# A change to a kernel

A Trainium2 kernel in raw Bass. Each change is traced through the code before it is run; then its result is given, and at the end why.

## The inputs

The reference program's inputs, by name, type and shape:

~~~text
x: float32 [4, 1024, 256]
ctx_1024: float32 [4, 77, 256]
mask_BxSxS2_bk1: bool [4, 1024, 77]
L0_attn_Wq: float32 [256, 256]
L0_attn_bq: float32 [256]
L0_attn_Wk: float32 [256, 256]
L0_attn_bk: float32 [256]
L0_attn_Wv: float32 [256, 256]
L0_attn_bv: float32 [256]
L0_attn_Wo: float32 [256, 256]
L0_attn_bo: float32 [256]
L0_attn_W_cross: float32 [16, 16, 16]
L0_attn_shift_weights: float32 [16, 8]
L0_attn_gate: float32 [16]
L0_xattn_Wq: float32 [256, 256]
L0_xattn_Wk: float32 [256, 256]
L0_xattn_Wv: float32 [256, 256]
L0_xattn_Wo: float32 [256, 256]
L0_ffn_w_gate: int32 [768, 256]
L0_ffn_w_up: int32 [768, 256]
L0_ffn_w_down: int32 [256, 768]
~~~

## The kernel

This version passes the check below. Parts that the changes do not touch are left out, as marked.

~~~python
from contextlib import ExitStack
import concourse.bass as bass
from concourse import mybir
F32 = mybir.dt.float32
F32R = mybir.dt.float32r
BF16 = mybir.dt.bfloat16
I32 = mybir.dt.int32
U8 = mybir.dt.uint8
ALU = mybir.AluOpType
ACT = mybir.ActivationFunctionType
AX = mybir.AxisListType.X
P = 128
NEG = -1.0e30
EPS = 1e-5
HG = 4
# ... lines 16 to 18 left out
def need(eng, semaphore, count):
    if count > 0:
        eng.wait_ge(semaphore, count)
def program(nc, x, ctx_t, mask_t, Wq, bq, Wk_t, bk, Wv_t, bv, Wo_t, bo, W_cross, shift_w, gate,
            xWq, xWk, xWv, xWo, gate_t, up_t, down_t, out):
    B, S, D = x.shape
    S2 = ctx_t.shape[2]
    H, HD = W_cross.shape[0], W_cross.shape[1]
    MS = shift_w.shape[1]
    HID = gate_t.shape[1]
    KT = D // P
    HT = HID // P
    CH = 512
    J = CH // P
    G = B * H // HG
    GB = H // HG
    HP = P // HD
    SK = 80
# ... lines 37 to 39 left out
    VW = 2 * HD
    VC = HD + 1
    NKT = S // P
    NB = 3
    SCALE = float(HD) ** -0.5
    WSCALE = 1.0 / 127.0
    NCH = B * S // CH
    DT = S * H // P
    assert (D, HD, S, S2 <= SK, HG * VW, NCH) == (256, 16, 1024, True, P, 2 * B)
    def dram(name, shape, dt):
        return nc.dram_tensor(name, shape, dt, kind="Internal").ap()
    qk3 = dram("qk3", (2, B, KT, 3, P, S), BF16)
    vs = dram("vs", (G, P, NKT, VC * HG), F32)
    rd3 = dram("rd3", (B, 3, H, S), BF16)
    xq3 = dram("xq3", (B, KT, 3, P, S), BF16)
    xk3 = dram("xk3", (KT, 3, P, B * SK), BF16)
    xrd3 = dram("xrd3", (B, 3, H, S), BF16)
    xv = x.rearrange("b (h j p) d -> (b h) p j d", j=J, p=P)
    ov = out.rearrange("b (h j p) d -> (b h) p j d", j=J, p=P)
    root = ExitStack()
    with root:
        side = ["left"]
        def sb(scope, name, shape, dt=F32):
            return scope.enter_context(nc.sbuf_tensor(name, shape, dt, side=side[0]))
        def sem(name):
            return root.enter_context(nc.semaphore(name))
        def sems(name, n):
            return [sem(f"{name}{i}") for i in range(n)]
        bank = [root.enter_context(nc.psum_tensor(f"bank{i}", [P, 512], F32)) for i in range(8)]
# ... lines 69 to 74 left out
        ident = sb(root, "ident", [P, P])
# ... lines 76 to 88 left out
        vx = sb(root, "vx", [SK, B, H, VC])
# ... lines 90 to 104 left out
        def cut_products(dst, terms):
            n = 0
            for a, b in terms:
                for i, j in ((0, 0), (0, 1), (1, 0)):
                    mm = nc.tensor.matmul(dst, a[:, i], b[:, j], start=(n == 0), stop=(n == 3 * len(terms) - 1))
                    n += 1
            return mm
# ... lines 112 to 139 left out
        xnt = sb(qkv, "a_xnt", [P, 2, 2, KT, CH], F32R)
        parts = sb(qkv, "a_parts", [P, 2, 4, 3, CH], BF16)
        rest = sb(qkv, "a_rest", [P, 4, CH])
# ... lines 143 to 145 left out
        ctx = sb(qkv, "ctx", [P, KT, B * S2])
        kp = sb(qkv, "kp", [P, KT, 3, B, SK], BF16)
        kr = sb(qkv, "kr", [P, KT, B, S2])
# ... lines 149 to 193 left out
        def qkv_sync(sp):
            sp.dma_start(xres[:, 0], xv[0]).then_inc(ldx[0], 16)
            for t in range(KT):
                hs = slice(t * HP, (t + 1) * HP)
# ... lines 198 to 200 left out
            for t in range(KT):
                hs = slice(t * HP, (t + 1) * HP)
# ... lines 203 to 217 left out
            def chunk(c):
                b, u = c // 2, c % 2
                for n in range(4):
                    sp.wait_ge(s_lo, 4 * c + n + 1)
                    sp.dma_start(qk3[1 - n // KT, b, n % KT, :, :, u * CH:(u + 1) * CH].rearrange("c p s -> p c s"),
# ... lines 223 to 239 left out
            for u in range(2):
                sp.wait_ge(so[u], 64 * B)
                sp.wait_ge(vo[u], 16 * B)
            sp.wait_ge(ko, 16 * KT)
            sp.wait_ge(s_later, 16 * 4)
        AHEAD_AT = {(NCH - 3, 0): 2, (NCH - 3, 1): 2, (NCH - 2, 0): 2, (NCH - 2, 1): 2, (NCH - 1, 0): 2, (NCH - 1, 1): 1}
        N_AHEAD = sum(AHEAD_AT.values())
        def ahead(c, w):
            at = sum(AHEAD_AT[k] for k in AHEAD_AT if k < (c, w))
            return range(at, at + AHEAD_AT.get((c, w), 0))
# ... lines 250 to 256 left out
        def qkv_gpsimd(g):
            nc.gpsimd.memset(blk[:], 1.0).then_inc(s_g, 1)
            nc.gpsimd.memset(tau[:], 0.0).then_inc(s_g, 1)
            nc.gpsimd.memset(ident[:], 0.0).then_inc(s_g, 1)
# ... lines 261 to 268 left out
            nc.gpsimd.affine_select(out=ident[:], in_=ident[:], compare_op=ALU.not_equal, fill=1.0,
# ... lines 270 to 297 left out
            for h in range(HG):
                nc.gpsimd.tensor_copy(tri_q[:, h, :], trif[:, 0, :]).then_inc(s_con, 1)
                nc.gpsimd.tensor_copy(tri_k[:, h, :], trif[:, 1, :]).then_inc(s_con, 1)
                nc.gpsimd.tensor_scalar(negid[:, h, :], ident[0:MR, 0:SK], NEG, None, ALU.mult).then_inc(s_con, 1)
            nc.gpsimd.tensor_copy(identb[:], ident[:]).then_inc(s_con, 1)
# ... lines 303 to 323 left out
        def qkv_vector(v):
# ... lines 325 to 378 left out
            for o in range(KT):
                ps = bank[CTXK[o]][:, 0:B * S2].rearrange("p (b s) -> p b s", b=B)
# ... lines 381 to 411 left out
        def qkv_scalar(a):
# ... lines 413 to 420 left out
            def normalise1(c):
# ... lines 422 to 424 left out
                for j in range(J):
                    nc.scalar.activation(xn[:, u, j], xres[:, c, j], ACT.Identity, scale=rstd[:, u, j:j + 1],
# ... lines 427 to 429 left out
            nc.scalar.activation(wk[:, 0], n_k[:], ACT.Identity).then_inc(s_wh, 1)
            a.wait_ge(s_wv, 32)
            nc.scalar.activation(wv[:, 0], n_v[:], ACT.Identity).then_inc(s_wh, 1)
            def turned(c):
                need(a, s_vm, 2 * (c - 1))
                for k in range(KT):
                    a.wait_ge(s_tr, KT * c + k + 1)
                    nc.scalar.activation(xnt[:, c % 2, 0, k], bank[TB[k]][:], ACT.Identity).then_inc(s_xh, 1)
            turned(0)
            a.wait_ge(s_con, 3)
            for o in range(KT):
                a.wait_ge(s_cx, o + 1)
                nc.scalar.activation(kp[:, o, 2, :, 0:S2],
                                     bank[CTXK[o]][:, 0:B * S2].rearrange("p (b s) -> p b s", b=B),
                                     ACT.Identity).then_inc(s_kh, 1)
            for i in range(2):
                a.wait_ge(s_cx, KT + i + 1)
                nc.scalar.activation(vx[0:S2, 2 * i:2 * i + 2, :, 0:HD],
                                     bank[CTXV[i]][0:S2, :].rearrange("p (b h d) -> p b h d", b=2, h=H),
                                     ACT.Identity).then_inc(s_vx, 1)
            a.wait_ge(s_fold, 2)
            nc.scalar.activation(qkb[:, 1, :], FOLDB, ACT.Identity).then_inc(s_a, 1)
            for k in range(KT):
                nc.scalar.activation(wq[:, 0, k], bank[FOLD[k]][:, 0:D], ACT.Identity).then_inc(s_wqh, 1)
            normalise1(1)
            def high(c, n):
                a.wait_ge(s_qk, 4 * c + n + 1)
                nc.scalar.activation(parts[:, c % 2, n, part_at(n, 0)], bank[QKB[n]][:], ACT.Identity,
                                     bias=qkb[:, n // KT, n % KT:n % KT + 1]).then_inc(s_hi, 1)
            def middle(c, n):
                a.wait_ge(s_r, 4 * c + n + 1)
                nc.scalar.activation(parts[:, c % 2, n, part_at(n, 1)], rest[:, n], ACT.Identity).then_inc(s_m, 1)
            a.wait_ge(s_a, 2)
            for c in range(NCH):
# ... lines 464 to 467 left out
                if c + 1 < NCH:
                    turned(c + 1)
# ... lines 470 to 476 left out
        def qkv_tensor(t):
            def turn(c):
                t.wait_ge(s_xn, J * (c + 1))
                if c > NCH - 2:
                    t.wait_ge(s_mxe, ahead(c - 2, 1).stop)
                for k in range(KT):
                    need(t, s_xt, KT * (c - 1) + k + 1)
                    for j in range(J):
                        m = nc.tensor.transpose(bank[TB[k]][:, j * P:(j + 1) * P],
                                                xn[:, c % 2, j, k * P:(k + 1) * P], ident[:])
                    m.then_inc(s_tr, 1)
            def values(c, w):
# ... lines 489 to 491 left out
                for i in range(2):
                    tok = slice((2 * w + i) * P, (2 * w + i + 1) * P)
# ... lines 494 to 497 left out
            turn(0)
            t.wait_ge(s_ctx, 16 * 3)
            for o in range(KT):
                for k in range(KT):
                    m = nc.tensor.matmul(bank[CTXK[o]][:, 0:B * S2], xwk[:, k, o * P:(o + 1) * P], ctx[:, k],
# ... lines 503 to 525 left out
            for c in range(NCH):
                t.wait_ge(s_xt, KT * (c + 1))
                for n in range(4):
# ... lines 529 to 536 left out
                    if n == 1 and c + 1 < NCH:
                        turn(c + 1)
# ... lines 539 to 544 left out
        def self_plan():
# ... lines 546 to 553 left out
            for half in range(2):
                for kt in range(4 * half + 4):
# ... lines 556 to 561 left out
                    sets.append((half, kt, first, len(st_units), kt == 0, kt == 4 * half + 3, q0, n, hb))
# ... lines 563 to 570 left out
        ring.append(("t", 1))
        NMX = len(ring)
        NPS, LAG, LATE = 16, 3, 3
        MXB, STB, PVB = (0, 1, 2), (3, 4, 5), (6, 7)
# ... lines 575 to 577 left out
        plan, at = [], 0
        for u in range(NST):
            plan.append(("s", u, 0))
            plan += [("p", s, -1) for s in range(len(sets)) if joint_end[s] - 1 == NST + u - LAG]
            plan += [("p", s, 0) for s in range(len(sets)) if joint_end[s] - 1 == u - LAG]
            if u == LATE:
                plan.append(("r", NMX - 1, 0))
            upto = max(0, u - LATE + 1) * (NMX - 1) // (NST - LATE)
            plan += [("r", n, 1) for n in range(at, upto)]
            at = upto
        side[0] = "right"
        stq, stk, va = [], [], []
        def place_self(scope, n):
            for i in range(len(stq), len(stq) + n):
                stq.append(sb(scope, f"stq{i}", [P, 2, HG, 512], BF16))
                stk.append(sb(scope, f"stk{i}", [P, HG, S], BF16))
                va.append(sb(scope, f"va{i}", [P, NKT, VC, HG]))
# ... lines 595 to 615 left out
        NOUT = 16 * (HG + 1)
        def load_self(eng, g):
# ... lines 618 to 622 left out
            heads = slice(HG * (i % 2), HG * (i % 2 + 1))
# ... lines 624 to 633 left out
        def self_sync(sp):
# ... lines 635 to 649 left out
            for g in range(G):
                maxima(g, 1)
                if g:
                    store(g - 1)
                    if g + NB - 1 < G:
                        sp.wait_ge(s_pv, g * NST)
                        load_self(sp, g + NB - 1)
                if g + 1 < G:
# ... lines 658 to 663 left out
            store(G - 1)
# ... lines 665 to 672 left out
        def self_vector(v, some):
# ... lines 674 to 701 left out
            for g in range(G):
                item(g, NMX - 1)
                if g + 1 < G:
# ... lines 705 to 710 left out
        def self_scalar(a):
            def outputs(g, c):
                if c == 0:
                    need(a, us[g % 2], NOUT * (g // 2))
                a.wait_ge(s_pv, g * NST + half_end[c])
                nc.scalar.activation(u_out[:, g % 2, c * 512:(c + 1) * 512], bank[PVB[c]][:],
                                     ACT.Identity).then_inc(s_u, 1)
            for i in range(2, NB):
                load_self(a, i)
            for g in range(G):
# ... lines 721 to 730 left out
            outputs(G - 1, 1)
        def self_tensor(t, some):
            def maxima(g, n):
# ... lines 734 to 745 left out
                for h in range(hb):
                    mm = nc.tensor.matmul(dst[:, h * w:(h + 1) * w],
# ... lines 748 to 750 left out
                if diag:
                    mm = nc.tensor.matmul(dst[:, 0:hb * w].rearrange("p (h w) -> p h w", h=hb)[:, :, w - P:w],
                                          identb[:], tri_q[:, 0:hb], start=False, stop=True, skip_group_check=True)
                mm.then_inc(s_mxf, 1)
            def scores(g, u):
# ... lines 756 to 763 left out
                for h in range(hb):
                    mm = nc.tensor.matmul(dst[:, h * n:(h + 1) * n],
                                          stk[i][0:RM, h0 + h, kt * P:(kt + 1) * P], stq[i][0:RM, half, h0 + h, q0:q0 + n],
                                          start=(h == 0), stop=not diag, skip_group_check=True)
                if diag:
                    mm = nc.tensor.matmul(dst[:, 0:hb * n].rearrange("p (h n) -> p h n", h=hb)[:, :, 0:P],
                                          identb[:], tri_k[:, 0:hb], start=False, stop=True, skip_group_check=True)
                mm.then_inc(s_st, 1)
            def products(g, s):
                half, kt, first, end, fresh, last, q0, n, hb = sets[s]
# ... lines 774 to 776 left out
                for h in range(HG):
                    mm = nc.tensor.matmul(bank[PVB[half]][h * VW:h * VW + VC, q0:512], va[g % NB][:, kt, :, h],
                                          prob[:, (g * NST + first + h // hb) % NPS, (h % hb) * n:(h % hb + 1) * n],
                                          start=fresh, stop=last)
                mm.then_inc(s_pv, end - first)
# ... lines 782 to 787 left out
            for g in range(G):
                for what, which, ahead in plan:
                    if g == G - 1 and what == "s" and which in EARLY:
                        if which == min(EARLY):
                            t.wait_ge(s_mxe, G * NMX)
# ... lines 793 to 797 left out
                    elif what == "r" and g + ahead < G:
                        maxima(g + ahead, which)
            for s in range(len(sets)):
                if joint_end[s] - 1 > NST - 1 - LAG:
                    products(G - 1, s)
# ... lines 803 to 821 left out
        OB, QB, BB, EB = (0, 1), (4, 5), (6, 7), 2
        TB2 = (2, 3)
# ... lines 824 to 830 left out
        def shares(v, b):
            for w in range(2):
                v.wait_ge(us[w], NOUT * 2 * (b + 1))
# ... lines 834 to 844 left out
        def spread(t, c, k):
# ... lines 846 to 849 left out
            nc.tensor.matmul(bank[EB if c < N_EARLY else BB[k]][:], sel[:, k], rd[:, b, u * CH:(u + 1) * CH],
                             start=True, stop=True).then_inc(s_bc, 1)
        def quotients(v, c, k):
            b, u = c // 2, c % 2
            v.wait_ge(s_bc, KT * c + k + 1)
            o = oall[:, b, k, u * CH:(u + 1) * CH]
            nc.vector.tensor_tensor(o, bank[EB if c < N_EARLY else BB[k]][:], o, ALU.mult).then_inc(s_on, 1)
        def project2(t, c):
            t.wait_ge(s_on, KT * (c + 1))
            for w in range(2):
                need(t, s_x1, 2 * (c - 1) + w + 1)
                for i in range(2):
                    for k in range(KT):
                        mm = nc.tensor.matmul(bank[OB[w]][:, i * D:(i + 1) * D],
                                              oall[:, c // 2, k, (c % 2) * CH + (2 * w + i) * P:(c % 2) * CH + (2 * w + i + 1) * P], wo[:, k],
                                              start=(k == 0), stop=(k == KT - 1))
                mm.then_inc(s_pj, 1)
        def sums2(v, c):
            u = c % 3
            v.wait_ge(s_xb, J * (c + 1))
            for w in range(2):
                v.wait_ge(s_pj, 2 * c + w + 1)
                x_ = xres[:, c, 2 * w:2 * w + 2].rearrange("p j d -> p (j d)")
                nc.vector.tensor_tensor(x_, bank[OB[w]][:], x_, ALU.add).then_inc(s_x1, 1)
# ... lines 874 to 884 left out
        def early(at, fn):
            self_early[at] = fn
# ... lines 887 to 902 left out
        def mid_sync(sp):
            def store_queries(c, n):
                b, u = c // 2, c % 2
                sp.wait_ge(cs_lo, KT * c + n + 1)
                sp.dma_start(xq3[b, n, :, :, u * CH:(u + 1) * CH].rearrange("c p s -> p c s"),
                             cparts[:, u, n]).then_inc(cso[u], 16)
            load_keys(sp)
            for c in range(NCH):
                for n in range(KT):
                    store_queries(c, n)
                if c == 0:
                    store_shares(sp, B - 1)
                    load_shares(sp, B - 1)
# ... lines 916 to 920 left out
            for w in range(2):
                sp.wait_ge(cso[w], 16 * KT * B)
# ... lines 923 to 934 left out
        def mid_vector(v):
# ... lines 936 to 943 left out
            for c in range(NCH):
# ... lines 945 to 953 left out
                if c == 0:
                    shares(v, B - 1)
        def mid_scalar(a):
            def normalise(c):
                a.wait_ge(cs_nm, c + 1)
                need(a, cs_tr, KT * (c - 1))
                for j in range(J):
                    nc.scalar.activation(cxn[:, c % 2, j], xres[:, c, j], ACT.Identity,
                                         scale=crstd[:, c % 3, j:j + 1],
                                         bias=cneg[:, c % 3, j:j + 1]).then_inc(cs_xn, 1)
            def turned(c):
                need(a, cs_q, KT * (c - 1))
                for k in range(KT):
                    a.wait_ge(cs_tr, KT * c + k + 1)
                    nc.scalar.activation(cxnt[:, c % 2, k], bank[TB2[k]][:], ACT.Identity).then_inc(cs_xt, 1)
            def middle(c, n):
                a.wait_ge(cs_r, KT * c + n + 1)
                nc.scalar.activation(cparts[:, c % 2, n, 1], crest[:, n], ACT.Identity).then_inc(cs_m, 1)
            normalise(0)
            normalise(1)
            turned(0)
            for c in range(NCH):
                need(a, cso[c % 2], 16 * KT * (c // 2))
                for n in range(KT):
                    a.wait_ge(cs_q, KT * c + n + 1)
                    nc.scalar.activation(cparts[:, c % 2, n, 0], bank[QB[n]][:], ACT.Identity, scale=SCALE).then_inc(cs_hi, 1)
                    if c == NCH - 1 and n == 0:
                        send_maxima3(a, 0, 0)
                if c + 1 < NCH:
                    turned(c + 1)
# ... lines 984 to 996 left out
        def mid_tensor(t):
            def turn(c):
                t.wait_ge(cs_xn, J * (c + 1))
                for k in range(KT):
                    need(t, cs_xt, KT * (c - 1) + k + 1)
                    for j in range(J):
                        mm = nc.tensor.transpose(bank[TB2[k]][:, j * P:(j + 1) * P],
                                                 cxn[:, c % 2, j, k * P:(k + 1) * P], ident[:])
                    mm.then_inc(cs_tr, 1)
            project2(t, 2)
            turn(0)
            t.wait_ge(s_u, 2 * G)
            for k in range(KT):
                spread(t, 3, k)
            for c in range(NCH):
                t.wait_ge(cs_xt, KT * (c + 1))
                for n in range(KT):
                    need(t, cs_r, KT * (c - 1) + n + 1)
                    for k in range(KT):
                        mm = nc.tensor.matmul(bank[QB[n]][:], xwq[:, k, n * P:(n + 1) * P], cxnt[:, c % 2, k],
                                              start=(k == 0), stop=(k == KT - 1))
                    mm.then_inc(cs_q, 1)
                    lead_tensor(t, c, n)
                if c + 4 < NCH:
                    for k in range(KT):
                        spread(t, c + 4, k)
                if c + 1 < NCH:
                    turn(c + 1)
                lead_tensor(t, c, KT)
                if c + 3 < NCH:
                    project2(t, c + 3)
            t.wait_ge(cs_xt, KT * NCH)
        NST2, NPS2, LAG2, AHEAD, LATE2 = 2 * HG, 8, 3, 2, 2
        def cross_items(g):
            todo = [[] for u in range(NST2)]
# ... lines 1032 to 1041 stand in the diff
                for n, item in enumerate(ring):
                    todo[n * NST2 // len(ring)].append(item)
                return todo
            if g + AHEAD - 1 < G:
                todo[LATE2].append(("t", g + AHEAD - 1, 1))
            if g + AHEAD < G:
                ring = maxima_of(g + AHEAD)
                for n, item in enumerate(ring):
                    todo[LATE2 + n * (NST2 - LATE2) // len(ring)].append(item)
            return todo
        NMX_G = 9
        def maxima_of(g):
            return [("m", g, m) for m in range(6)] + [("t", g, 0)] + [("m", g, m) for m in range(6, 8)]
        lead2 = maxima_of(0) + [("t", 0, 1)]
        steps2 = [cross_items(g) for g in range(G)]
        order2 = lead2 + [item for step in steps2 for due in step for item in due]
        place2 = {item: n for n, item in enumerate(order2)}
        NMX2 = len(order2)
        N_LATE = NCH - 2
        plan2 = []
        for u in range(NST2):
            plan2.append(("s", u, 0))
            plan2 += [("p", half, -1) for half in range(2) if HG * (half + 1) - 1 == NST2 + u - LAG2]
            plan2 += [("p", half, 0) for half in range(2) if HG * (half + 1) - 1 == u - LAG2]
            plan2.append(("r", u, 0))
        XMXB, XPVB = (0, 1, 6), (2, 7)
        LEAD_AT = {(NCH - 3, KT): 3, (NCH - 2, 0): 1, (NCH - 2, 1): 2, (NCH - 2, KT): 3}
        def lead_range(c, n):
            at = sum(LEAD_AT[k] for k in sorted(LEAD_AT) if k < (c, n))
            return range(at, at + LEAD_AT.get((c, n), 0))
# ... lines 1072 to 1078 left out
        xs_mxe = sem("d_mxe")
# ... lines 1080 to 1084 left out
        xs_pv = sem("d_pv")
        xs_u = sem("d_u")
        xus = sems("d_us", 2)
        s_iw = sems("d_iw", 3)
        NPC, PW = 4, KT * HID // 4
        s_ff = sem("d_ff")
        s_fl = sem("d_fl")
        def load_keys(sp):
            sp.wait_ge(s_u, 2 * G)
# ... lines 1094 to 1099 left out
        def load_later(sp):
            sp.wait_ge(s_pad, 2)
            sp.dma_start(mk[S2:MR].rearrange("p b s -> p (b s)").rearrange("p (n s) -> p n s", s=512),
                         ones[S2:MR, None, :].to_broadcast([MR - S2, B * S // 512, 512])).then_inc(xs_set, 16)
            sp.dma_start(xstk[R:RM].rearrange("p h b s -> p (h b s)").rearrange("p (n s) -> p n s", s=512),
                         minus[:, None, :].to_broadcast([2, H * B * SK // 512, 512])).then_inc(xs_set, 16)
        def load_weight(sp, n):
            if n == 2:
                sp.wait_ge(s_fl, NPC)
            src = (gate_t, up_t, down_t)[n]
            sp.dma_start(iw[:, n % 2].rearrange("p (t n) -> p t n", n=src.shape[1]),
# ... lines 1111 to 1113 left out
        def ffn_weight_high(a, x):
            n, j = x // NPC, x % NPC
            a.wait_ge(s_iw[n], 16)
            i = iw[:, n % 2, j * PW:(j + 1) * PW]
            nc.scalar.activation(i.bitcast(F32), i, ACT.Identity, scale=WSCALE).then_inc(s_ff, 1)
            a.wait_ge(s_ff, 2 * x + 1)
            nc.scalar.activation(piece((wg, wu, wd)[n][:, 0], j), i.bitcast(F32), ACT.Identity).then_inc(s_ff, 1)
        def ffn_weight_low(g, x):
            n, j = x // NPC, x % NPC
            w = (wg, wu, wd)[n]
            g.wait_ge(s_ff, 2 * x + 2)
            nc.gpsimd.tensor_tensor(piece(w[:, 1], j), iw[:, n % 2, j * PW:(j + 1) * PW].bitcast(F32),
                                    piece(w[:, 0], j).bitcast(F32), ALU.subtract).then_inc(s_fl, 1)
        def masks(a):
            a.wait_ge(s_mu, 16)
            nc.scalar.activation(mk[0:S2], mku[0:S2], ACT.Identity).then_inc(s_mk, 1)
# ... lines 1130 to 1137 left out
        def send_maxima3(eng, g, c):
            eng.wait_ge(xs_mxe, place2["t", g, c] + 1)
            eng.dma_start(xstq[g % GB][R:RM, c].rearrange("a h q -> a (h q)"),
                          xmrow[:, g % 2, c]).then_inc(xmd[g % 2][c], 16)
        def cross_sync(sp):
            def maxima(g, c):
                send_maxima3(sp, g, c)
            for g in range(G):
                b, i = g // GB - 1, g % GB
                if g + GB - 1 < G:
# ... lines 1148 to 1151 left out
                if g + 1 < G:
# ... lines 1153 to 1157 left out
                if g + AHEAD < G:
# ... lines 1159 to 1163 left out
            store_sums3(sp, G - 1)
        def cross_gpsimd(g):
            for x in range(3 * NPC):
                ffn_weight_low(g, x)
            power3(g, 0)
        def cross_vector(v, some):
            def item(N):
# ... lines 1171 to 1173 left out
                if kind == "t":
                    nc.vector.tensor_copy(xmrow[:, g % 2, m], src[0:32, 0:P // 2].bitcast(BF16)).then_inc(xs_mxe, 1)
                elif kind == "s":
                    o = sums_of(g, m)
                    nc.vector.tensor_tensor(o, src[:], o, ALU.mult).then_inc(xs_mxe, 1)
                elif kind == "o":
                    x_ = xres[:, g, 2 * m:2 * m + 2].rearrange("p j d -> p (j d)")
                    nc.vector.tensor_tensor(x_, src[:], x_, ALU.add).then_inc(xs_mxe, 1)
                else:
                    half, r = m // 4, m % 4
                    nc.vector.tensor_reduce(xpm[:, half, :, r], src[:, 0:HG * SK].rearrange("p (h w) -> p h w", h=HG),
                                            AX, ALU.max).then_inc(xs_mxe, 1)
                    if r == 3:
                        v.wait_ge(xs_mxe, N + 1)
# ... lines 1188 to 1196 left out
            for g in range(G):
# ... lines 1198 to 1200 left out
                for u, due in enumerate(steps2[g]):
                    if b >= 0 and i == 1 and u == 4:
                        shares3(v, b)
                    for _ in due:
                        item(N)
                        N += 1
                if g == G - 3:
                    moments3(v, 0)
                if g == G - 2:
                    normalise3(v, 0)
        def cross_scalar(a):
            def outputs(g, c):
                if c == 0:
                    need(a, xus[g % 2], NOUT * (g // 2))
                a.wait_ge(xs_pv, g * NST2 + HG * (c + 1))
                nc.scalar.activation(xu[:, g % 2, c * 512:(c + 1) * 512], bank[XPVB[c]][:],
                                     ACT.Identity).then_inc(xs_u, 1)
            for g in range(G):
                for u in range(NST2):
                    U = g * NST2 + u
                    a.wait_ge(xs_st, U + 1)
                    need(a, xs_pv, U + 1 - NPS2)
                    nc.scalar.activation(xprob[:, U % NPS2], bank[STB[U % NSB]][0:SK, :], ACT.Exp).then_inc(xs_ex, 1)
                    if u == NST2 - 1:
                        outputs(g, 0)
                    if g and u == LAG2:
                        outputs(g - 1, 1)
                    if u == NST2 - 2 and 1 <= g <= 3 * NPC:
# ... lines 1229 to 1234 stand in the diff
                kind, g, m = order2[N]
                i, b = g % GB, g // GB
                dst = bank[XMXB[N % NMB]]
                if kind == "m" and m == 0:
                    t.wait_ge(xld[i], 32 * len(Q_RUNS) * (b + 1))
                need(t, xs_mxe, N + 1 - NMB)
                if kind == "s":
                    t.wait_ge(s_rl2, 16 * (g // 2 + 1))
                    nc.tensor.matmul(dst[:], sel[:, m], shares_of(g), start=True, stop=True).then_inc(xs_mxf, 1)
                    return
                if kind == "o":
                    t.wait_ge(xs_mxe, place2["s", g, KT - 1] + 1)
                    project3(dst, g, m).then_inc(xs_mxf, 1)
                    return
                if kind == "t":
                    t.wait_ge(xs_mt, 2 * g + m + 1)
                    nc.tensor.transpose(dst[0:32, 0:P // 2].bitcast(BF16),
                                        xmt[:, m].rearrange("p t m -> p (t m)"), identb[:]).then_inc(xs_mxf, 1)
                    return
                for h in range(HG):
                    nc.tensor.matmul(dst[:, h * SK:(h + 1) * SK], xstq[i][0:R, m // 4, h, m % 4 * P:(m % 4 + 1) * P],
                                     xstk[0:R, i * HG + h, b], start=(h == 0), stop=False, skip_group_check=True)
                nc.tensor.matmul(dst[:, 0:HG * SK], mk[:, b, m * P:(m + 1) * P], negid[:].rearrange("k h l -> k (h l)"),
                                 start=False, stop=True, skip_group_check=True).then_inc(xs_mxf, 1)
            def scores(g, u):
# ... lines 1260 to 1267 left out
                q = slice(half * 512, half * 512 + 512)
                at = (i * HG + h) * B * SK + b * SK
                cols = min(P, H * B * SK - at)
                nc.tensor.matmul(dst[0:cols, :], xstk[:].rearrange("p h b s -> p (h b s)")[0:RM, at:at + cols],
# ... lines 1272 to 1274 left out
            def products(g, half):
                i, b = g % GB, g // GB
                need(t, xs_u, 2 * g + half - 1)
                t.wait_ge(xs_ex, g * NST2 + HG * (half + 1))
                for h in range(HG):
                    mm = nc.tensor.matmul(bank[XPVB[half]][h * VW:h * VW + VC, :], vx[:, b, i * HG + h],
                                          xprob[:, (g * NST2 + half * HG + h) % NPS2], start=True, stop=True)
                mm.then_inc(xs_pv, HG)
            if some:
                if some[0] == 0:
                    t.wait_ge(s_kx, 16 * KT * len(K_RUNS))
                    t.wait_ge(s_mk, 1)
                    t.wait_ge(xs_set, 32)
                    t.wait_ge(s_x1, 2 * NCH)
                    t.wait_ge(s_on, KT * NCH)
                for N in some:
                    item(N)
                return
            N = len(lead2)
            for g in range(G):
                for what, which, ahead in plan2:
                    if what == "s":
                        scores(g, which)
                    elif what == "p" and g + ahead >= 0:
                        products(g + ahead, which)
                    elif what == "r":
# ... lines 1301 to 1306 stand in the diff
        s_rd2 = sem("e_rd")
        s_rs2 = sem("e_rs")
        s_rl2 = sem("e_rl")
        es_bc = sem("e_bc")
        es_on = sem("e_on")
        es_op = sem("e_op")
        es_x2 = sem("e_x2_")
        es_sum = sem("e_sum")
        es_pow = sem("e_pow")
        es_xn = sem("e_xn_")
        es_tr = sem("e_tr")
        es_xh = sem("e_xh")
        es_xt = sem("e_xt")
        es_gu = sem("e_gu")
        es_sg = sem("e_sg_")
        es_h = sem("e_h")
        es_hh = sem("e_hh")
        es_hl = sem("e_hl")
        es_y = sem("e_y")
        es_yo = sem("e_yo_")
        yd = sems("e_yd", 2)
        def store_sums3(sp, g):
            b, i = g // GB, g % GB
            if i == 0 and b >= 2:
                sp.wait_ge(xs_mxe, place2["o", 2 * (b - 2) + 1, 1] + 1)
            sp.wait_ge(xs_u, 2 * g + 2)
            for h in range(HG):
                row = HD * (HG * (i % 2) + h)
                sp.dma_start(oall2[row:row + HD, b % 2, i // 2],
                             xu[h * VW:h * VW + HD, g % 2]).then_inc(xus[g % 2], 16)
            rows = S // DT * HG
            sp.dma_start(den2[rows * i:rows * (i + 1), b % 2],
                         xu[HD:P:VW, g % 2].rearrange("a (c t) -> a c t", t=DT)).then_inc(xus[g % 2], 16)
# ... lines 1340 to 1345 left out
        def shares3(v, b):
            for w in range(2):
                v.wait_ge(xus[w], NOUT * 2 * (b + 1))
            need(v, s_rs2, 16 * (b - 1))
            n, q = 5 * b, b % 2
            nc.vector.reciprocal(den2[:, q], den2[:, q]).then_inc(s_rd2, 1)
            for part in range(2):
                v.wait_ge(s_rd2, n + 2 * part + 1)
                nc.vector.tensor_copy(xr3[:, q, part], den2[:, q]).then_inc(s_rd2, 1)
                v.wait_ge(s_rd2, n + 2 * part + 2)
                if part == 0:
                    nc.vector.tensor_tensor(den2[:, q], den2[:, q], xr3[:, q, 0], ALU.subtract).then_inc(s_rd2, 1)
                else:
                    nc.vector.tensor_tensor(xr3[:, q, 2], den2[:, q], xr3[:, q, 1], ALU.subtract).then_inc(s_rd2, 1)
        def sums_of(c, k):
            return oall2[:, c // 2 % 2, k, c % 2 * CH:(c % 2 + 1) * CH]
        def shares_of(c):
            return rd2[:, c // 2 % 2, c % 2 * CH:(c % 2 + 1) * CH]
        def project3(dst, c, w):
            for i in range(2):
                for k in range(KT):
                    mm = nc.tensor.matmul(dst[:, i * D:(i + 1) * D], sums_of(c, k)[:, (2 * w + i) * P:(2 * w + i + 1) * P],
                                          xwo[:, k], start=(k == 0), stop=(k == KT - 1))
            return mm
        def power3(g, c):
            g.wait_ge(es_sum, NSUM * (c + 1))
            need(g, es_xn, J * (c - 1))
            nc.gpsimd.tensor_tensor(erstd[:, c % 2], eve[:, c % 2], mhalf[:], ALU.pow).then_inc(es_pow, 1)
        def moments3(v, c):
            if c < N_LATE:
                v.wait_ge(xs_mxe, place2["o", c, 1] + 1)
            else:
                v.wait_ge(es_x2, 2 * (c - N_LATE) + 2)
            moments(v, es_sum, c, xres[:, c], estat[:, c % 2], emom[:, c % 2], eve[:, c % 2])
        def normalise3(v, c):
            u = c % 2
            v.wait_ge(es_pow, c + 1)
            need(v, es_tr, KT * (c - 1))
            for j in range(J):
# ... lines 1385 to 1398 stand in the diff
                nc.gpsimd.tensor_tensor(ht[:, c % 2, 1, h], hf[:, h % 2], ht[:, c % 2, 0, h].bitcast(F32),
                                        ALU.subtract).then_inc(es_hl, 1)
            hidden_low(0, 0)
            hidden_low(0, 1)
            for c in range(NCH):
                more = c + 1 < NCH
                if more:
                    power3(g, c + 1)
                hidden_low(c, 2)
                hidden_low(c, 3)
                hidden_low(c, 4)
                hidden_low(c, 5)
                if more:
                    hidden_low(c + 1, 0)
                    hidden_low(c + 1, 1)
        def ffn_vector(v):
            def hidden(c, h):
                if h == 0:
                    need(v, es_y, 2 * (c - 1))
                v.wait_ge(es_sg, HT * c + h + 1)
                need(v, es_hl, HT * c + h - 1)
                nc.vector.tensor_tensor(hf[:, h % 2], bank[5 + 2 * (h % 2)][:], sg[:, h % 2], ALU.mult).then_inc(es_h, 1)
                v.wait_ge(es_h, HT * c + h + 1)
                nc.vector.tensor_copy(ht[:, c % 2, 0, h], hf[:, h % 2]).then_inc(es_hh, 1)
# ... lines 1423 to 1429 stand in the diff
                    v.wait_ge(es_bc, KT * x + k + 1)
                    o = sums_of(N_LATE + x, k)
                    nc.vector.tensor_tensor(o, bank[TB2[k]][:], o, ALU.mult).then_inc(es_on, 1)
            def sums3(x):
                for w in range(2):
                    v.wait_ge(es_op, 2 * x + w + 1)
                    x_ = xres[:, N_LATE + x, 2 * w:2 * w + 2].rearrange("p j d -> p (j d)")
                    nc.vector.tensor_tensor(x_, bank[OB[w]][:], x_, ALU.add).then_inc(es_x2, 1)
            turned_low(0)
            hidden(0, 0)
            hidden(0, 1)
            for c in range(NCH):
                more = c + 1 < NCH
                if c in LATE_AT:
                    quotients3(c - 1)
                if more:
                    moments3(v, c + 1)
                hidden(c, 2)
# ... lines 1448 to 1461 stand in the diff
                need(v, yd[c % 2], 16 * (c // 2))
                if c == 0:
                    for w in range(2):
                        v.wait_ge(xus[w], NOUT * (G // 2))
                for w in range(2):
                    v.wait_ge(es_y, 2 * c + w + 1)
                    nc.vector.tensor_tensor(yo[:, c % 2, 2 * w:2 * w + 2].rearrange("p j d -> p (j d)"), bank[OB[w]][:],
# ... lines 1469 to 1484 stand in the diff
                more = c + 1 < NCH
# ... lines 1486 to 1505 stand in the diff
                need(t, es_h, HT * c + h - 1)
                for w_, o in ((wg, 4), (wu, 5)):
                    mm = cut_products(bank[o + 2 * (h % 2)][:],
                                      [(w_[:, :, k, h * P:(h + 1) * P], exnt[:, c % 2, :, k]) for k in range(KT)])
                mm.then_inc(es_gu, 1)
            def spread3(x):
                t.wait_ge(s_rl2, 16 * B)
                for k in range(KT):
                    nc.tensor.matmul(bank[TB2[k]][:], sel[:, k], shares_of(N_LATE + x), start=True, stop=True).then_inc(es_bc, 1)
            def down(c):
                t.wait_ge(es_hl, HT * (c + 1))
                if c in LATE_AT:
                    t.wait_ge(es_x2, 2 * c)
                for w in range(2):
                    need(t, es_yo, 2 * (c - 1) + w + 1)
                    for i in range(2):
                        tok = slice((2 * w + i) * P, (2 * w + i + 1) * P)
# ... lines 1523 to 1533 stand in the diff
                            mm = nc.tensor.matmul(bank[OB[w]][:, i * D:(i + 1) * D], ht[:, c % 2, x, h, tok], wd[:, y, h],
                                                  start=(h == 0 and i == 0 and n == 0),
                                                  stop=(h == HT - 1 and i == 1 and n == 2), skip_group_check=True)
# ... lines 1537 to 1545 stand in the diff
                if c in LATE_AT:
                    spread3(c - 1)
                gate_up(c, 2)
                if c in LATE_AT:
                    t.wait_ge(es_on, KT * c)
                    for w in range(2):
                        t.wait_ge(es_yo, 2 * (c - 1) + w + 1)
# ... lines 1553 to 1559 stand in the diff
                down(c)
# ... lines 1561 to 1567 stand in the diff
        rd = sb(keep, "rd", [3 * H, B, S], BF16)
        den = sb(keep, "den", [P, B, DT])
        r3 = sb(keep, "r3", [P, 2, 3, DT], BF16)
        cstat = sb(keep, "c_stat", [P, 3, J, 6])
        cmom = sb(keep, "c_mom", [P, 3, 6, J])
        cve = sb(keep, "c_ve", [P, 3, J])
        crstd = sb(keep, "c_rstd", [P, 3, J])
        cneg = sb(keep, "c_neg", [P, 3, J])
        self_left = root.enter_context(ExitStack())
        place_self(self_left, NB - 2)
        prob = sb(self_left, "prob", [P, NPS, 512])
        u_out = sb(self_left, "u_out", [P, 2, S])
        self_left.close()
        self_right.close()
        mid_only = root.enter_context(ExitStack())
        cparts = sb(mid_only, "c_parts", [P, 2, KT, 3, CH], BF16)
        crest = sb(mid_only, "c_rest", [P, KT, CH])
        cxn = sb(mid_only, "c_xn", [P, 2, J, D])
        cxnt = sb(mid_only, "c_xnt", [P, 2, KT, CH])
        mku = sb(mid_only, "mku", [SK, B, S], U8)
        side[0] = "right"
        cross = root.enter_context(ExitStack())
        xpm = sb(cross, "xpm", [P, 2, HG, 4])
        xmt = sb(cross, "xmt", [P, 2, 2, HG * 4], BF16)
        xmrow = sb(cross, "xmrow", [2 * HG * 4, 2, 2, P], BF16)
        xstk = sb(cross, "xstk", [P, H, B, SK], BF16)
        mk = sb(cross, "mk", [MR, B, S], BF16)
        xstq = [sb(cross, f"xstq{i}", [P, 2, HG, 512], BF16) for i in range(GB - 1)]
        side[0] = "left"
        mid_only.close()
        keep.close()
        ffn_left = root.enter_context(ExitStack())
        oall2 = sb(ffn_left, "oall2", [P, 2, KT, S])
        rd2 = sb(ffn_left, "rd2", [3 * H, 2, S], BF16)
        den2 = sb(ffn_left, "den2", [P, 2, DT])
        xr3 = sb(ffn_left, "xr3", [P, 2, 3, DT], BF16)
        estat = sb(ffn_left, "e_stat", [P, 2, J, 6])
        emom = sb(ffn_left, "e_mom", [P, 2, 6, J])
        eve = sb(ffn_left, "e_ve", [P, 2, J])
        erstd = sb(ffn_left, "e_rstd", [P, 2, J])
        exn = sb(ffn_left, "e_xn", [P, 2, J, D])
        wg = sb(ffn_left, "wg", [P, 2, KT, HID], F32R)
# ... lines 1610 to 1624 stand in the diff
        with nc.Block() as block:
            @block.sync
            def _(sp):
                qkv_sync(sp)
                barrier(sp, 1)
                self_sync(sp)
                mid_sync(sp)
                arrive(sp)
                sp.wait_ge(s_phase, 10)
                cross_sync(sp)
                ffn_sync(sp)
                barrier(sp, 3)
            @block.gpsimd
            def _(g):
                qkv_gpsimd(g)
                barrier(g, 1)
                self_gpsimd(g)
                mid_gpsimd(g)
                barrier(g, 2)
                cross_gpsimd(g)
                ffn_gpsimd(g)
                barrier(g, 3)
            @block.vector
# ... lines 1648 to 1682 left out
def kernel(**inputs):
# ... lines 1684 to 1716 left out
    for name, a in laid:
        a = np.ascontiguousarray(a)
        arrays[name] = a
        args.append(nc.dram_tensor(name, a.shape, mybir.dt.from_np(a.dtype), kind="ExternalInput").ap())
# ... lines 1721 to 1724 left out
~~~

## The check

Each version is built for the chip and then run in the instruction-level simulator with its race detector on. The run must end, and the outputs must be finite and agree with the reference within bounds. A version can fail by a data race, a semaphore race, a deadlock, NaN or inf, wrong values, a read of memory that it has not written, or a refusal by the build. The simulator fills memory that was never written with NaN and refuses most reads of bytes that still belong to an earlier tile.

## Change 1, to the kernel above

~~~diff
--- before.py
+++ after.py
@@ -1032,10 +1032,11 @@
             b, i = g // GB - 1, g % GB
             if b >= 0 and i == 3:
                 for u in range(2):
-                    todo[4 * u].append(("s", 2 * b + u, 0))
-                    todo[4 * u + 1].append(("s", 2 * b + u, 1))
-                    todo[4 * u + 2].append(("o", 2 * b + u, 0))
-                    todo[4 * u + 3].append(("o", 2 * b + u, 1))
+                    at = (3 if g == G - 1 else 4) * u
+                    todo[at].append(("s", 2 * b + u, 0))
+                    todo[at + 1].append(("s", 2 * b + u, 1))
+                    todo[at + 2].append(("o", 2 * b + u, 0))
+                    todo[at + 3].append(("o", 2 * b + u, 1))
             if g == 0:
                 ring = maxima_of(1) + maxima_of(AHEAD)
                 ring.insert(NMX_G + 1, ("t", 1, 1))
@@ -1229,6 +1230,7 @@
                         if g == 1:
                             a.wait_ge(s_phase, 10)
                         ffn_weight_high(a, g - 1)
+            ffn_turned(a, 0)
             outputs(G - 1, 1)
         def cross_tensor(t, some):
             def item(N):
@@ -1301,6 +1303,9 @@
                         for _ in steps2[g][which]:
                             item(N)
                             N += 1
+            t.wait_ge(xs_mxe, NMX2)
+            need(t, xs_u, 2 * G - 2)
+            ffn_turn(t, 0)
             for half in range(2):
                 if HG * (half + 1) - 1 > NST2 - 1 - LAG2:
                     products(G - 1, half)
@@ -1385,14 +1390,38 @@
                 nc.vector.tensor_scalar(exn[:, u, j], xres[:, c, j], emom[:, u, 0, j:j + 1], erstd[:, u, j:j + 1],
                                         ALU.subtract, ALU.mult).then_inc(es_xn, 1)
         LATE_AT = (1, 2)
+        def TB3(c):
+            return TB2 if c else OB
+        def ffn_turn(t, c):
+            t.wait_ge(es_xn, J * (c + 1))
+            for k in range(KT):
+                need(t, es_xt, KT * (c - 1) + k + 1)
+                for j in range(J):
+                    mm = nc.tensor.transpose(bank[TB3(c)[k]][:, j * P:(j + 1) * P],
+                                             exn[:, c % 2, j, k * P:(k + 1) * P], ident[:])
+                mm.then_inc(es_tr, 1)
+        def ffn_turned(a, c):
+            if c == 0:
+                a.wait_ge(s_fl, 3 * NPC)
+            if c == 1:
+                a.wait_ge(xus[0], NOUT * (G // 2))
+            need(a, es_gu, HT * (c - 1))
+            for k in range(KT):
+                a.wait_ge(es_tr, KT * c + k + 1)
+                nc.scalar.activation(exnt[:, c % 2, 0, k], bank[TB3(c)[k]][:], ACT.Identity).then_inc(es_xh, 1)
         def ffn_sync(sp):
             store_shares3(sp, B - 1)
             load_shares3(sp, B - 1)
-            for c in range(NCH):
+            for c in range(NCH - 1):
                 sp.wait_ge(es_yo, 2 * c + 2)
                 sp.dma_start(ov[c], yo[:, c % 2]).then_inc(yd[c % 2], 16)
+            c = NCH - 1
+            for w in range(2):
+                j = slice(2 * w, 2 * w + 2)
+                sp.wait_ge(es_yo, 2 * c + w + 1)
+                sp.dma_start(ov[c][:, j], yo[:, c % 2, j]).then_inc(yd[c % 2], 16)
             for u in range(2):
-                sp.wait_ge(yd[u], 16 * B)
+                sp.wait_ge(yd[u], 16 * (B + u))
         def ffn_gpsimd(g):
             def hidden_low(c, h):
                 g.wait_ge(es_hh, HT * c + h + 1)
@@ -1423,7 +1452,7 @@
             def turned_low(c):
                 for k in range(KT):
                     v.wait_ge(es_xh, KT * c + k + 1)
-                    nc.vector.tensor_tensor(exnt[:, c % 2, 1, k], bank[TB2[k]][:], exnt[:, c % 2, 0, k].bitcast(F32),
+                    nc.vector.tensor_tensor(exnt[:, c % 2, 1, k], bank[TB3(c)[k]][:], exnt[:, c % 2, 0, k].bitcast(F32),
                                             ALU.subtract).then_inc(es_xt, 1)
             def quotients3(x):
                 for k in range(KT):
@@ -1448,14 +1477,14 @@
                 if more:
                     normalise3(v, c + 1)
                 hidden(c, 3)
-                if c == 0:
-                    shares3(v, B - 1)
                 if c in LATE_AT:
                     sums3(c - 1)
                 hidden(c, 4)
                 if more:
                     turned_low(c + 1)
                 hidden(c, 5)
+                if c == 0:
+                    shares3(v, B - 1)
                 if more:
                     hidden(c + 1, 0)
                     hidden(c + 1, 1)
@@ -1469,16 +1498,10 @@
                                             xres[:, c, 2 * w:2 * w + 2].rearrange("p j d -> p (j d)"),
                                             ALU.add).then_inc(es_yo, 1)
         def ffn_scalar(a):
-            def turned(c):
-                need(a, es_gu, HT * (c - 1))
-                for k in range(KT):
-                    a.wait_ge(es_tr, KT * c + k + 1)
-                    nc.scalar.activation(exnt[:, c % 2, 0, k], bank[TB2[k]][:], ACT.Identity).then_inc(es_xh, 1)
             def silu(c, h):
                 a.wait_ge(es_gu, HT * c + h + 1)
                 need(a, es_h, HT * c + h - 1)
                 nc.scalar.activation(sg[:, h % 2], bank[4 + 2 * (h % 2)][:], ACT.Silu).then_inc(es_sg, 1)
-            turned(0)
             silu(0, 0)
             silu(0, 1)
             for c in range(NCH):
@@ -1486,20 +1509,12 @@
                 for h in range(2, HT - 1):
                     silu(c, h)
                 if more:
-                    turned(c + 1)
+                    ffn_turned(a, c + 1)
                 silu(c, HT - 1)
                 if more:
                     silu(c + 1, 0)
                     silu(c + 1, 1)
         def ffn_tensor(t):
-            def turn(c):
-                t.wait_ge(es_xn, J * (c + 1))
-                for k in range(KT):
-                    need(t, es_xt, KT * (c - 1) + k + 1)
-                    for j in range(J):
-                        mm = nc.tensor.transpose(bank[TB2[k]][:, j * P:(j + 1) * P],
-                                                 exn[:, c % 2, j, k * P:(k + 1) * P], ident[:])
-                    mm.then_inc(es_tr, 1)
             def gate_up(c, h):
                 if h == 0:
                     t.wait_ge(es_xt, KT * (c + 1))
@@ -1523,11 +1538,11 @@
                         mm = cut_products(bank[OB[w]][:, i * D:(i + 1) * D],
                                           [(ht[:, c % 2, :, h, tok], wd[:, :, h]) for h in range(HT)])
                     mm.then_inc(es_y, 1)
-            def down_part(c, h):
+            def down_part(c, h, halves=range(2)):
                 if h == 0:
                     t.wait_ge(es_yo, 2 * c)
                 t.wait_ge(es_hl, HT * c + h + 1)
-                for w in range(2):
+                for w in halves:
                     for i in range(2):
                         tok = slice((2 * w + i) * P, (2 * w + i + 1) * P)
                         for n, (x, y) in enumerate(((0, 0), (0, 1), (1, 0))):
@@ -1537,9 +1552,7 @@
                     if h == HT - 1:
                         mm.then_inc(es_y, 1)
             t.wait_ge(s_fl, 3 * NPC)
-            t.wait_ge(xs_mxe, NMX2)
-            t.wait_ge(xs_u, 2 * G - 1)
-            turn(0)
+            t.wait_ge(xs_u, 2 * G)
             gate_up(0, 0)
             gate_up(0, 1)
             for c in range(NCH - 1):
@@ -1553,7 +1566,7 @@
                         project3(bank[OB[w]], N_LATE + c - 1, w).then_inc(es_op, 1)
                 for h in range(3, HT - 1):
                     gate_up(c, h)
-                turn(c + 1)
+                ffn_turn(t, c + 1)
                 gate_up(c, HT - 1)
                 gate_up(c + 1, 0)
                 gate_up(c + 1, 1)
@@ -1561,7 +1574,11 @@
             for h in range(HT):
                 if h + 2 < HT:
                     gate_up(NCH - 1, h + 2)
-                down_part(NCH - 1, h)
+                if h + 2 < HT:
+                    down_part(NCH - 1, h)
+            for w in range(2):
+                for h in range(HT - 2, HT):
+                    down_part(NCH - 1, h, [w])
         qkv.close()
         keep = root.enter_context(ExitStack())
         oall = sb(keep, "oall", [P, B, KT, S])
@@ -1610,15 +1627,15 @@
         wu = sb(ffn_left, "wu", [P, 2, KT, HID], F32R)
         wd = sb(ffn_left, "wd", [P, 2, HT, D], F32R)
         cross_left = root.enter_context(ExitStack())
+        iw = sb(cross_left, "iw", [P, 2, KT * HID], I32)
         xu = sb(cross_left, "xu", [P, 2, S])
         xprob = sb(cross_left, "xprob", [SK, NPS2, 512])
-        iw = sb(cross_left, "iw", [P, 2, KT * HID], I32)
         xstq.append(sb(cross_left, f"xstq{GB - 1}", [P, 2, HG, 512], BF16))
         cross_left.close()
         cross.close()
         last = root.enter_context(ExitStack())
+        exnt = sb(last, "e_xnt", [P, 2, 2, KT, CH], F32R)
         yo = sb(last, "e_yo", [P, 2, J, D])
-        exnt = sb(last, "e_xnt", [P, 2, 2, KT, CH], F32R)
         sg = sb(last, "e_sg", [P, 2, CH])
         hf = sb(last, "e_hf", [P, 2, CH])
         ht = sb(last, "e_ht", [P, 2, 2, HT, CH], F32R)
~~~

### Trace

1. The hunks in order.
- `cross_items`: for g = G-1 the second chunk's items start at slot 3, not 4 (`todo`, `place2`).
- `cross_scalar`: `ffn_turned(a, 0)` goes before `outputs(G - 1, 1)`.
- `cross_tensor`: waits on `xs_mxe` and `xs_u`, then `ffn_turn(t, 0)`, before the last `products`.
- New `TB3`, `ffn_turn`, `ffn_turned`: chunk 0 uses banks 0,1, the others banks 2,3. There are new waits on `s_fl` and `xus[0]`.
- `ffn_sync`: the last chunk is stored in halves, with `yd` totals changed.
- `turned_low` reads `TB3`; `shares3(v, B - 1)` moves after `hidden(0, 5)`.
- `ffn_scalar`/`ffn_tensor`: the old turns go, and `xs_u` is waited to 2G.
- `down_part` gains `halves`; the tail is reordered.
- `iw` moves ahead of `xu`; `exnt` moves ahead of `yo`.

2. Sizes. The `vx` copies make B = 4, `NCH` = 8, `GB` = 4 and G = 16. `hidden(c, 5)` with `HT - 1` gives HT = 6, HID = 768. `NST2` = 8.

3. Item order. For g = 15, b = 2: chunk 4 gets slots 0,1,2,3 and chunk 5 gets slots 3,4,5,6. At slot 3 `("o",4,1)` precedes `("s",5,0)`, so the sequence of items is unchanged. Both engines walk `steps2`, and `place2` is built from it. Item o(5,0) still follows s(5,1). `s` for chunk 5 waits `s_rl2` ≥ 48, whose `shares3(v, 2)` ran in g = 13. Slots only move earlier inside g = 15, so no index or cycle appears.

4. Can the early turn hit a live bank? `ffn_turn(t, 0)` writes banks 0,1, which belong to `XMXB` = (0,1,6). `t.wait_ge(xs_mxe, NMX2)` needs every Vector evacuation, and Tensor's own earlier writes are in order. Banks 0 and 1 are free.

5. Does the early turn deadlock? It needs `es_xn` ≥ 4 from `normalise3(v, 0)` at g = 14, which needs `power3(g, 0)` after the twelve `ffn_weight_low`. Those need `ffn_weight_high` at g = 1..12. All lie earlier. `xs_u` ≥ 30 is met by `outputs(14, 1)` at g = 15, u = 3.
Scalar, after exp 128 and `outputs(15, 0)` (which needs `xs_pv` ≥ 124, from the u = 6 products), waits `es_tr` 1 and 2. Tensor supplies these before `products(15, 1)`. That product needs `xs_ex` ≥ 128 and `xs_u` ≥ 30, both already satisfied without the turn. `outputs(15, 1)` then waits `xs_pv` ≥ 128. The chain has no cycle.

6. Removed waits. The old `xs_mxe` wait moved up. `xs_u` 2G-1 became 2G, since `gate_up(0, 1)` writes banks 6,7 and bank 7 now has its last product after the turn. 32 includes `outputs(15, 1)`. Bank 6 is covered by `NMX2`, and banks 3,4,5 by `xs_ex` 128 in `products`. Bank 2 is covered by count 31.

7. Readers of chunk 0's turn: Scalar after `es_tr`, Vector after `es_xh`, in the same `TB3(0)` banks. The next writer of 0,1 is `down(0)`. Before it, `gate_up(0, 0)` waited `es_xt` ≥ 2, which is both Vector reads. For c = 1, `need(t, es_xt, k + 1)` is weak for banks 2,3, but step 6 frees them. `spread3(0)` at c = 1 comes after `gate_up(1, 0)`, whose wait is `es_xt` ≥ 4.

8. Layout from the start of `cross_left`, bytes per partition: `iw` 0..12288, `xu` 12288..20480, `xprob` 20480..36864, `xstq3` 36864..45056. In `last`: `exnt` 0..16384, `yo` 16384..24576, `sg` 24576..28672, `hf` 28672..32768, `ht` 32768..81920. Totals are unchanged, so there is no space question.
`exnt` chunk 0 (0..8192) lies in `iw` only. Its last readers are Scalar itself and GpSimd; `a.wait_ge(s_fl, 3 * NPC)` covers the latter. Vector's low half follows `es_xh`.

9. `exnt` chunk 1 is 8192..16384: the tail of `iw` plus exactly `xu[:, 0]` (12288..16384). The readers of `xu[:, 0]` are the DMAs of even g. `a.wait_ge(xus[0], NOUT * (G // 2))` is 80·8 = 640, which is every increment: 8 groups × 5 × 16. Only the full total passes, which is what the Trainium skill's DMA page asks of completion counts.

10. `yo` covers `xu[:, 1]` and `xprob` slots 0,1. Vector waits both `xus` at c = 0, and `es_y` ≥ 1 follows `products(15, 1)` on Tensor, whose matmuls complete in program order by the Trainium skill's TensorE page. `sg` over `xprob` slots 2,3: Scalar already waited `xs_pv` ≥ 128. `hf` follows `es_sg`; `ht` over slots 6,7 and `xstq3` follows the same chain.

11. Start of the cross phase. Scalar writes `xprob` in g = 0 before its `s_phase` wait. `ffn_left` sums to 68544 bytes, so `xprob` moves to 89024..105408 above that stack's base, now over the old `u_out` at 96640..104832. Do its store DMAs still read? `shares(v, B - 1)` waits all `us` counts, and the lead items wait `s_x1` and `s_on`, while later `cs_r` increments, after `shares`, order Scalar too. That closes it.
`iw` now starts at 68544, over `cxn`'s tail, `cxnt` and part of `mku`, where before it lay above them. The calls of `load_weight` are left out. In `cross_sync` they would follow `sp.wait_ge(s_phase, 10)`. Nothing printed issues one earlier, so no fault can be drawn.

12. Moved `shares3(v, 3)`: it needs `xus` totals, which need `xs_u` 32, given before `ffn_scalar`. Its consumer `spread3(0)` runs at c = 1 on Tensor, after `down(0)`. Does `down(0)` hold anything back? It needs `es_hl` ≥ 6, and Vector's `hidden(0, 5)` precedes `shares3`. `hidden(1, 0)` and `hidden(1, 1)` need no share. `ffn_sync` stores and loads the shares before waiting on `es_yo`. No cycle.

13. Last chunk. `down_part(7, h)` runs for h = 0..3 on both halves, then w = 0 with h = 4,5, then w = 1 with h = 4,5. Each bank's `start` occurs once, at h = 0, and its `stop` at h = 5, i = 1. `es_y` reaches 15 then 16. Vector reads bank 0 while Tensor writes bank 1, which are separate banks. `gate_up(7, 5)` comes at h = 3, ahead of its use.

14. Stores. c = 7: `es_yo` ≥ 15 and 16 gate the two halves, with matching slices of `ov[7]` and `yo`. `yd[0]` ends at 64 = 16·4; `yd[1]` ends at 48 + 32 = 80 = 16·5. Vector's last `need` is 48, complete before either half is issued.

15. Weighing. No fault appears in the printed lines. The riskiest new access is `exnt` chunk 1 over `xu[:, 0]`, closed by the `xus[0]` wait. The early chunk 0 write over `iw` is closed by `s_fl`. The remaining doubt is the unseen place of the first `iw` load. The forecast is a pass.

Verdict before the run: it passes the check (chance of passing: 87 in 100).

### Result

The version passed the check. It also gave the right result on a Trainium2 chip.

## Why change 1 passed

A near version failed with a data race:

~~~text
PsumBankConflict: PSUM bank conflict (core 0): PE WRITE(bank2) and the earlier Activation READ(bank2) both use PSUM bank 2, partitions 0-31, and nothing orders them: the earlier instruction is Activation instruction #1043 and engine PE is only synchronized with Activation instructions through #1039.
Prior Instruction I-7278 : ACT Activation wait:S[d_pv]>=124 out=[dt.float32@xu_set+1024:[[2048, 128], [1, 512]]] in=[dt.float32@bank2_set:[[512, 128], [1, 512]], 0, 1, 0] func=ActivationFunctionType.Identity  update:S[d_u]++1
[cut]
~~~

From that version to this one:

~~~diff
--- before.py
+++ after.py
@@ -1391,4 +1391,6 @@
                                         ALU.subtract, ALU.mult).then_inc(es_xn, 1)
         LATE_AT = (1, 2)
+        def TB3(c):
+            return TB2 if c else OB
         def ffn_turn(t, c):
             t.wait_ge(es_xn, J * (c + 1))
@@ -1396,5 +1398,5 @@
                 need(t, es_xt, KT * (c - 1) + k + 1)
                 for j in range(J):
-                    mm = nc.tensor.transpose(bank[TB2[k]][:, j * P:(j + 1) * P],
+                    mm = nc.tensor.transpose(bank[TB3(c)[k]][:, j * P:(j + 1) * P],
                                              exn[:, c % 2, j, k * P:(k + 1) * P], ident[:])
                 mm.then_inc(es_tr, 1)
@@ -1407,5 +1409,5 @@
             for k in range(KT):
                 a.wait_ge(es_tr, KT * c + k + 1)
-                nc.scalar.activation(exnt[:, c % 2, 0, k], bank[TB2[k]][:], ACT.Identity).then_inc(es_xh, 1)
+                nc.scalar.activation(exnt[:, c % 2, 0, k], bank[TB3(c)[k]][:], ACT.Identity).then_inc(es_xh, 1)
         def ffn_sync(sp):
             store_shares3(sp, B - 1)
@@ -1451,5 +1453,5 @@
                 for k in range(KT):
                     v.wait_ge(es_xh, KT * c + k + 1)
-                    nc.vector.tensor_tensor(exnt[:, c % 2, 1, k], bank[TB2[k]][:], exnt[:, c % 2, 0, k].bitcast(F32),
+                    nc.vector.tensor_tensor(exnt[:, c % 2, 1, k], bank[TB3(c)[k]][:], exnt[:, c % 2, 0, k].bitcast(F32),
                                             ALU.subtract).then_inc(es_xt, 1)
             def quotients3(x):
~~~

The delicate move is `ffn_turn(t, 0)`, now ahead of `products(15, 1)`. At that point Tensor has waited for `xs_mxe` ≥ `NMX2` and for `xs_u` ≥ 2G-2 = 30, and of the `outputs` the latter covers those up to `outputs(14, 1)`. `outputs(15, 0)` still reads bank 2 (`XPVB[0]`) after `xs_pv` ≥ 15·8 + 4 = 124, and it raises `xs_u` to 31, which nothing there awaits.

The near version transposed into `TB2[0]` = bank 2. Its message names exactly that pair: a PE write against an Activation read waiting `S[d_pv]>=124`, with nothing ordering them.

`return TB2 if c else OB` sends chunk 0 to banks 0 and 1. Those belong to `XMXB = (0, 1, 6)`, whose Vector readers all raise `xs_mxe`, so the `NMX2` wait closes them. `ffn_turned` and `turned_low` read through the same `TB3(c)`. Bank 0 or 1 is next written by `down(0)`, after `gate_up(0, 0)` has waited `es_xt` ≥ 2. Later chunks may use bank 2, because `t.wait_ge(xs_u, 2 * G)` then stands before them.

The rule is in the message. The Trainium skill's PSUM page agrees: two engines on one bank and quadrant must be ordered, whatever the addresses. The near version on a chip: not run.

The trace in hindsight. The forecast was right. Step 4 decided it, with the counts of steps 5 to 7; step 6's "Bank 2 is covered by count 31" is the ordering that the early turn lacks. The trace did not say outright that `TB2` at that place would race. 

Recounted and agreeing: `xs_pv` 124 and 128, `xus[0]` 8·5·16 = 640, `exnt` chunk 1 at 8192..16384 over `xu[:, 0]` at 12288..16384, the 68544-byte `ffn_left` total, and `yd` totals 64 and 80.

Step 11 rested on left-out lines for the first `iw` load, now lower in the stack. The simulator pass settles that no race was detected there; the chip run gave the right result but does not by itself prove the ordering.

To carry over. When a PSUM write is moved ahead of the last products of the previous phase, list for each bank it touches the last reader on another engine, and check that the count awaited at the new place includes that reader. Here 30 fell one short for bank 2, while `NMX2` was enough for banks 0 and 1.
